# A change to a kernel

A Trainium2 kernel in raw Bass. Each change is traced through the code before it is run; then its result is given, and at the end why.

## The inputs

From the reference program:

~~~python
kernel_name = 'mk_xattn_seq_d1_seqx_r2_13e2b8'
_drawn_inputs = setup_inputs
def setup_inputs(seed: int=0):
    np.random.seed(seed)
    _w = jnp.asarray
    def _rec_inputs():
        import jax
        import jax.numpy as jnp
        _rk = jax.random.key(seed)
        x = -0.0002928 + 1 * jax.random.normal(jax.random.fold_in(_rk, 1), (8, 1024, 512), jnp.float32)
        _lenS = 1024 - jax.random.randint(jax.random.fold_in(_rk, 7), (8,), 0, max(1, 1024 // 4) + 1, jnp.int32)
        _lenS2 = 64 - jax.random.randint(jax.random.fold_in(_rk, 8), (8,), 0, max(1, 64 // 4) + 1, jnp.int32)
        _ctx_1024P = jax.random.normal(jax.random.fold_in(_rk, 11), (8, 16, 512), jnp.float32)
        _ctx_1024c = jax.random.dirichlet(jax.random.fold_in(_rk, 511), 0.3 * jnp.ones((16,), jnp.float32), (8, 64))
        _ctx_1024t = jnp.einsum('bsk,bkd->bsd', _ctx_1024c, _ctx_1024P)
        _ctx_1024t = _ctx_1024t * jax.lax.rsqrt(jnp.mean(jnp.square(_ctx_1024t)) + 1e-12) * 0.953939
        ctx_1024 = -1.39393e-06 + 0.999914 * (_ctx_1024t + 0.3 * jax.random.normal(jax.random.fold_in(_rk, 611), (8, 64, 512), jnp.float32))
        return (x, ctx_1024)
    x, ctx_1024 = _rec_inputs()
    def _L0_xattn_setup():
        import jax, jax.numpy as jnp
        import numpy as np
        D_MODEL = 512
        NUM_HEADS = 16
        D_K = D_MODEL // NUM_HEADS
        LN_EPS = 1e-05
        key = jax.random.key(seed)
        ks = jax.random.split(key, 9)
        B, S = (2, 1024)
        scale = 1.0 / np.sqrt(D_MODEL)
        return {'query': jax.random.normal(ks[0], (B, S, D_MODEL), jnp.float32), 'key': jax.random.normal(ks[1], (B, S, D_MODEL), jnp.float32), 'value': jax.random.normal(ks[2], (B, S, D_MODEL), jnp.float32), 'w_q': jax.random.normal(ks[3], (D_MODEL, D_MODEL), jnp.float32) * scale, 'w_k': jax.random.normal(ks[4], (D_MODEL, D_MODEL), jnp.float32) * scale, 'w_v': jax.random.normal(ks[5], (D_MODEL, D_MODEL), jnp.float32) * scale, 'w_o': jax.random.normal(ks[6], (D_MODEL, D_MODEL), jnp.float32) * scale, 'b_o': jnp.zeros((D_MODEL,), jnp.float32), 'ln_gamma': jnp.ones((D_MODEL,), jnp.float32), 'ln_beta': jnp.zeros((D_MODEL,), jnp.float32)}
    _L0_xattn_all = _L0_xattn_setup()
    _L0_xattn_in = {k: v for k, v in _L0_xattn_all.items() if k in ('w_q', 'w_k', 'w_v', 'w_o', 'b_o', 'ln_gamma', 'ln_beta')}
    del _L0_xattn_all
    return {'x': x, 'ctx_1024': ctx_1024, 'L0_xattn_w_q': _L0_xattn_in['w_q'], 'L0_xattn_w_k': _L0_xattn_in['w_k'], 'L0_xattn_w_v': _L0_xattn_in['w_v'], 'L0_xattn_w_o': _L0_xattn_in['w_o'], 'L0_xattn_b_o': _L0_xattn_in['b_o'], 'L0_xattn_ln_gamma': _L0_xattn_in['ln_gamma'], 'L0_xattn_ln_beta': _L0_xattn_in['ln_beta']}
def setup_inputs(seed=0):
    import zlib
    import numpy as np
    out = dict(_drawn_inputs(seed))
    spreads = {'L0_xattn_b_o': (0.0, 0.1),
     'L0_xattn_ln_gamma': (1.0, 0.2),
     'L0_xattn_ln_beta': (0.0, 0.1)}
    factors = {}
    for name, (base, spread) in spreads.items():
        noise = np.random.default_rng([zlib.crc32(name.encode()), seed]).standard_normal(out[name].shape)
        drawn = base * np.exp(spread * noise) if base else spread * noise
        out[name] = jnp.asarray(drawn.astype(out[name].dtype))
    for name, factor in factors.items():
        out[name] = (out[name] * factor).astype(out[name].dtype)
    return out
~~~

## The kernel

This version passes the check below.

~~~python
from collections import namedtuple
from contextlib import ExitStack
import concourse.bass as bass
from concourse import mybir
Step = namedtuple("Step", "c odd batch split stage1 stage2 output next_keys next_values")
def cross_attention_kernel(nc, xT, x, ctxT, wqT, wkT, wvT, woT, b_o, gamma, beta, out):
    fp32, fp32r = mybir.dt.float32, mybir.dt.float32r
    ALU, ACT, AX = mybir.AluOpType, mybir.ActivationFunctionType, mybir.AxisListType
    P = 128
    DM, ROWS = xT.shape
    CTX_ROWS = ctxT.shape[1]
    BATCHES, HEADS = 8, 16
    KEYS = CTX_ROWS // BATCHES
    DK = DM // HEADS
    KT = DM // P
    CHUNK = 512
    CHUNKS = ROWS // CHUNK
    G = KT
    HG = HEADS // G
    PAIRS = HG // 2
    TH = G * HG
    TILES = CHUNKS * G
    LAST = 4
    SCALE = float(DK) ** -0.5
    EPS = 1e-5
    assert CHUNKS == 2 * BATCHES and G == CHUNK // P and 2 * KEYS == P and KT * P == DM
    def step_of(c, odd, batch, whole=False):
        if whole:
            return Step(c, odd, batch, True, True, True, True, not odd, odd)
        return Step(c, odd, batch, 0 <= c + 2 < CHUNKS, 0 <= c + 1 < CHUNKS, 0 <= c < CHUNKS,
                    0 <= c - 1 < CHUNKS, not odd and 0 <= batch + 1 < BATCHES, odd and 0 <= batch < BATCHES)
    def all_slots(slot):
        def quarters(eng_step, before):
            for g in range(G):
                slot(eng_step, g, before if g == 0 else eng_step, (g - 1) % G)
        return quarters
    def all_steps(eng, slot):
        quarters = all_slots(slot)
        def fixed(c):
            return step_of(c, c % 2, (c + 1) // 2)
        for c in range(-2, 3):
            quarters(fixed(c), fixed(c - 1))
        with eng.Fori(1, BATCHES - 2) as i:
            even, odd = step_of(2 * i, 0, i, whole=True), step_of(2 * i + 1, 1, i + 1, whole=True)
            quarters(odd, even)
            quarters(step_of(2 * i + 2, 0, i + 1, whole=True), odd)
        for c in range(CHUNKS - 3, CHUNKS + 1):
            quarters(fixed(c), fixed(c - 1))
        slot(fixed(CHUNKS + 1), 0, fixed(CHUNKS), G - 1)
    def last_tile(st, g):
        return isinstance(st.c, int) and 4 * (st.c - 1) + g >= TILES - LAST
    def wait(eng, sem, value):
        if not isinstance(value, int) or value > 0:
            eng.wait_ge(sem, value)
    xT_v = xT.rearrange("(k p) n -> k p n", p=P)
    ctxT_v, wqT_v, wkT_v, wvT_v, woT_v = (
        a.rearrange("(k p) n -> k p n", p=P) for a in (ctxT, wqT, wkT, wvT, woT))
    with ExitStack() as ctx:
        def sb(name, shape, dt, stack=ctx):
            return stack.enter_context(nc.sbuf_tensor(name, shape, dt))
        def sem(name):
            return ctx.enter_context(nc.semaphore(name))
        wq_hi, wq_lo = sb("wq_hi", [P, KT, DM], fp32r), sb("wq_lo", [P, KT, DM], fp32r)
        wo_hi, wo_lo = sb("wo_hi", [P, KT, DM], fp32r), sb("wo_lo", [P, KT, DM], fp32r)
        keys_hi, keys_lo = sb("keys_hi", [P, G, CTX_ROWS], fp32r), sb("keys_lo", [P, G, CTX_ROWS], fp32r)
        values = sb("values", [P, BATCHES, HEADS // 2, DK], fp32)
        kbd_hi, kbd_lo = sb("kbd_hi", [P, G, HG * KEYS], fp32r), sb("kbd_lo", [P, G, HG * KEYS], fp32r)
        vbd_hi, vbd_lo = sb("vbd_hi", [P, G, PAIRS * P], fp32r), sb("vbd_lo", [P, G, PAIRS * P], fp32r)
        bias_row, gamma_row, beta_row = (sb(n, [P, DM], fp32) for n in ("bias_row", "gamma_row", "beta_row"))
        ident = sb("ident", [P, P], fp32)
        minus_half = sb("minus_half", [P, 1], fp32)
        xT_raw = sb("xT_raw", [P, KT, CHUNK], fp32)
        x_hi, x_lo = sb("x_hi", [P, 2, KT, CHUNK], fp32r), sb("x_lo", [P, 2, KT, CHUNK], fp32r)
        q_hi, q_lo = sb("q_hi", [P, 2, CHUNK], fp32r), sb("q_lo", [P, 2, CHUNK], fp32r)
        shifted = sb("shifted", [P, TH, KEYS], fp32)
        row_max, row_sum, row_inv = (sb(n, [P, TH], fp32) for n in ("row_max", "row_sum", "row_inv"))
        pT_hi, pT_lo = sb("pT_hi", [P, PAIRS, CHUNK], fp32r), sb("pT_lo", [P, PAIRS, CHUNK], fp32r)
        x_raw = sb("x_raw", [P, 2, DM], fp32)
        stats = sb("stats", [P, 2, 6], fp32)
        mean_var = sb("mean_var", [P, 2, 2], fp32)
        neg_mean, var_eps, rstd, shift = (sb(n, [P, 2], fp32) for n in ("neg_mean", "var_eps", "rstd", "shift"))
        with ExitStack() as first:
            wk_raw, wq_raw, ctx_raw, wv_raw, wo_raw = (
                sb(n, [P, KT, DM], fp32, first) for n in ("wk_raw", "wq_raw", "ctx_raw", "wv_raw", "wo_raw"))
        c_hi, c_lo = [None, None], [None, None]
        for odd in range(2):
            c_hi[odd] = sb(f"c_hi{odd}", [P, G, CHUNK], fp32r)
            c_lo[odd] = sb(f"c_lo{odd}", [P, G, CHUNK], fp32r)
        z = sb("z", [P, 2, DM], fp32)
        y = sb("y", [P, 2, DM], fp32)
        probs = sb("probs", [P, G, G, HG * KEYS], fp32)
        def ps(name, banks):
            return ctx.enter_context(nc.psum_tensor(name, [P, banks, 512], fp32))
        ps_q, ps_s, ps_t, ps_c, ps_o = ps("ps_q", 2), ps("ps_s", 2), ps("ps_t", 2), ps("ps_c", 1), ps("ps_o", 1)
        ps_k = [ps_q[:, 0, :], ps_q[:, 1, :], ps_s[:, 0, :], ps_s[:, 1, :]]
        ps_v = [ps_t[:, 0, :], ps_t[:, 1, :], ps_o[:, 0, :], ps_o[:, 0, :]]
        def output_bank(c, g):
            return ps_q[:, 0, :] if isinstance(c, int) and c >= CHUNKS - 1 and g % 2 else ps_o[:, 0, :]
        ctx_loaded, wk_loaded, wv_loaded, wq_loaded, wo_loaded = (
            [sem(f"{n}_loaded{k}") for k in range(KT)] for n in ("ctx", "wk", "wv", "wq", "wo"))
        rows_loaded = sem("rows_loaded")
        xT_loaded = [sem(f"xT_loaded{k}") for k in range(KT)]
        x_loaded = [sem(f"x_loaded{s}") for s in range(2)]
        y_stored = [sem(f"y_stored{s}") for s in range(2)]
        blocks_zeroed, ident_zeroed, ident_done = sem("blocks_zeroed"), sem("ident_zeroed"), sem("ident_done")
        keys_product, keys_hi_done, keys_lo_done = sem("keys_product"), sem("keys_hi_done"), sem("keys_lo_done")
        values_product, values_done = sem("values_product"), sem("values_done")
        wq_hi_done, wq_lo_done, wo_hi_done, wo_lo_done = (
            sem(n) for n in ("wq_hi_done", "wq_lo_done", "wo_hi_done", "wo_lo_done"))
        x_hi_done, x_lo_done = sem("x_hi_done"), sem("x_lo_done")
        q_product, q_hi_done, q_lo_done = sem("q_product"), sem("q_hi_done"), sem("q_lo_done")
        kbd_done, vbd_hi_done, vbd_lo_done = sem("kbd_done"), sem("vbd_hi_done"), sem("vbd_lo_done")
        scores_done, max_done, shifted_done, exp_done = (
            sem(n) for n in ("scores_done", "max_done", "shifted_done", "exp_done"))
        sum_done, inv_done, probs_done = sem("sum_done"), sem("inv_done"), sem("probs_done")
        pT_done, pT_hi_done, pT_lo_done = sem("pT_done"), sem("pT_hi_done"), sem("pT_lo_done")
        c_product, c_hi_done, c_lo_done = sem("c_product"), sem("c_hi_done"), sem("c_lo_done")
        o_product, biased_done, z_done = sem("o_product"), sem("biased_done"), sem("z_done")
        stats_done, mean_var_done, moments_done = sem("stats_done"), sem("mean_var_done"), sem("moments_done")
        rstd_done, shift_done, normed_done, scaled_done, y_done = (
            sem(n) for n in ("rstd_done", "shift_done", "normed_done", "scaled_done", "y_done"))
        last_scaled_done, last_y_done = sem("last_scaled_done"), sem("last_y_done")
        def value_blocks(t, half, g):
            return t[64 * half:64 * half + 64, g, :].rearrange("p (x c) -> p x c", c=64)[
                :, 0:4:3, DK * half:DK * half + DK]
        block = ctx.enter_context(nc.Block())
        @block.sync
        def _(sp):
            for k in range(KT):
                sp.dma_start(ctx_raw[:, k, :], ctxT_v[k, :, :]).then_inc(ctx_loaded[k], 16)
            for k in range(KT):
                sp.dma_start(xT_raw[:, k, :], xT_v[k, :, 0:CHUNK]).then_inc(xT_loaded[k], 16)
            for k in range(KT):
                sp.dma_start(wv_raw[:, k, :], wvT_v[k, :, :]).then_inc(wv_loaded[k], 16)
            for row, src in ((bias_row, b_o), (gamma_row, gamma), (beta_row, beta)):
                sp.dma_start(row[:, :], src.partition_broadcast(P)).then_inc(rows_loaded, 16)
            for s in range(2):
                sp.dma_start(x_raw[:, s, :], x[s * P:(s + 1) * P, :]).then_inc(x_loaded[s], 16)
            for k in range(KT):
                sp.dma_start(wo_raw[:, k, :], woT_v[k, :, :]).then_inc(wo_loaded[k], 16)
            def slot(st, g, before, gb):
                c = st.c
                tile = 4 * (c - 1) + g
                if (st.output or before.output) and (not isinstance(c, int) or 1 < tile < TILES - LAST + 2):
                    wait(sp, y_done, tile - 1)
                    sp.dma_start(out[bass.ds(P * (tile - 2), P), :], y[:, g % 2, :]).then_inc(y_stored[g % 2], 16)
                if st.output and (not isinstance(c, int) or tile + 2 < TILES):
                    wait(sp, biased_done, tile + 1)
                    sp.dma_start(x_raw[:, g % 2, :], x[bass.ds(P * (tile + 2), P), :]
                                 ).then_inc(x_loaded[g % 2], 16)
                if st.split and (not isinstance(c, int) or c + 3 < CHUNKS):
                    wait(sp, x_lo_done, 4 * (c + 2) + g + 1)
                    sp.dma_start(xT_raw[:, g, :], xT_v[g, :, bass.ds(CHUNK * (c + 3), CHUNK)]
                                 ).then_inc(xT_loaded[g], 16)
            all_steps(sp, slot)
            for n in range(LAST):
                sp.wait_ge(last_y_done, n + 1)
                tile = TILES - LAST + n
                sp.dma_start(out[P * tile:P * (tile + 1), :], y[:, tile % 2, :]).then_inc(y_stored[tile % 2], 16)
            for s in range(2):
                sp.wait_ge(y_stored[s], 16 * TILES // 2)
        @block.tensor
        def _(pe):
            for g in range(G):
                for k in range(KT):
                    if g == 0:
                        pe.wait_ge(wk_loaded[k], 16)
                        pe.wait_ge(ctx_loaded[k], 16)
                    mm = nc.tensor.matmul(ps_k[g], wk_raw[:, k, g * P:(g + 1) * P], ctx_raw[:, k, :],
                                          start=(k == 0), stop=(k == KT - 1))
                mm.then_inc(keys_product, 1)
            def project_values(first, count):
                for b2, k in (divmod(n, KT) for n in range(first, first + count)):
                    if b2 == 3 and k == 0:
                        pe.wait_ge(values_done, 3)
                    pe.wait_ge(wv_loaded[k], 16)
                    mm = nc.tensor.matmul(ps_v[b2], ctx_raw[:, k, b2 * P:(b2 + 1) * P], wv_raw[:, k, :],
                                          start=(k == 0), stop=(k == KT - 1))
                    if k == KT - 1:
                        mm.then_inc(values_product, 1)
            def three_passes(dst, pairs, first=True, last=True):
                passes = [p for (l_hi, l_lo), (r_hi, r_lo) in pairs
                          for p in ((l_lo, r_hi), (l_hi, r_lo), (l_hi, r_hi))]
                for n, (lhs, rhs) in enumerate(passes):
                    mm = nc.tensor.matmul(dst, lhs, rhs, start=(first and n == 0),
                                          stop=(last and n == len(passes) - 1))
                return mm
            def slot(st, g, before, gb):
                c = st.c
                if st.stage1:
                    n = 4 * (c + 1) + g
                    par = 1 - st.odd
                    if g == 0:
                        wait(pe, x_lo_done, n + 4)
                        if isinstance(c, int) and c == -1:
                            pe.wait_ge(wq_lo_done, KT)
                    if isinstance(c, int) and c == -1:
                        pe.wait_ge(keys_lo_done, g + 1)
                    wait(pe, q_lo_done, n - 1)
                    three_passes(ps_q[:, g % 2, :], [
                        ((wq_hi[:, k, g * P:(g + 1) * P], wq_lo[:, k, g * P:(g + 1) * P]),
                         (x_hi[:, par, k, :], x_lo[:, par, k, :])) for k in range(KT)]).then_inc(q_product, 1)
                if isinstance(c, int) and c == -1:
                    project_values(2 * g, 2)
                if st.stage2:
                    n = 4 * c + g
                    wait(pe, probs_done, n + 1)
                    wait(pe, pT_lo_done, n)
                    if isinstance(c, int) and c == 0 and g == 0:
                        pe.wait_ge(ident_done, 1)
                        pe.wait_ge(values_done, 2)
                    for pair in range(PAIRS):
                        for t in range(G):
                            mm = nc.tensor.transpose(ps_t[:, pair, t * P:(t + 1) * P],
                                                     probs[:, g, t, pair * P:(pair + 1) * P], ident[:, :])
                    mm.then_inc(pT_done, 1)
                if isinstance(c, int) and c == 0:
                    project_values(8 + 2 * g, 1)
                if st.output:
                    n = 4 * (c - 1) + g
                    par = 1 - st.odd
                    if g == 0:
                        wait(pe, c_lo_done, n + 3)
                        if isinstance(c, int) and c == 1:
                            pe.wait_ge(wo_lo_done, KT)
                    if isinstance(c, int) and c == 1 and g == 0:
                        pe.wait_ge(values_done, 4)
                    if isinstance(c, int) and c >= CHUNKS - 1 and (c, g) != (CHUNKS - 1, 0):
                        pe.wait_ge(z_done, n - 1)
                        pe.wait_ge(q_lo_done, 4 * CHUNKS)
                    else:
                        wait(pe, z_done, n)
                    groups = [((c_hi[par][:, k, g * P:(g + 1) * P], c_lo[par][:, k, g * P:(g + 1) * P]),
                               (wo_hi[:, k, :], wo_lo[:, k, :])) for k in range(KT)]
                    three_passes(output_bank(c, g), groups[:-1], last=False)
                    if g == 0:
                        wait(pe, c_lo_done, n + 4)
                    three_passes(output_bank(c, g), groups[-1:], first=False).then_inc(o_product, 1)
                if st.stage1:
                    n = 4 * (c + 1) + g
                    wait(pe, q_lo_done, n + 1)
                    if st.odd:
                        wait(pe, kbd_done, 4 * st.batch + g + 1)
                    wait(pe, shifted_done, n)
                    for t in range(G):
                        rows = slice(t * P, (t + 1) * P)
                        mm = three_passes(ps_s[:, t // 2, (t % 2) * HG * KEYS:(t % 2 + 1) * HG * KEYS], [
                            ((q_hi[:, g % 2, rows], q_lo[:, g % 2, rows]),
                             (kbd_hi[:, g, :], kbd_lo[:, g, :]))])
                    mm.then_inc(scores_done, 1)
                if isinstance(c, int) and c == 0:
                    project_values(9 + 2 * g, 1)
                if st.stage2:
                    n = 4 * c + g
                    wait(pe, pT_lo_done, n + 1)
                    wait(pe, c_lo_done, n)
                    if not st.odd:
                        wait(pe, vbd_lo_done, 4 * st.batch + g + 1)
                    three_passes(ps_c[:, 0, :], [
                        ((vbd_hi[:, g, pair * P:(pair + 1) * P], vbd_lo[:, g, pair * P:(pair + 1) * P]),
                         (pT_hi[:, pair, :], pT_lo[:, pair, :])) for pair in range(PAIRS)]).then_inc(c_product, 1)
            all_steps(pe, slot)
        @block.scalar
        def _(act):
            def to_hi(dst, src):
                return nc.scalar.activation(dst, src, ACT.Copy)
            for k in range(KT):
                act.dma_start(wk_raw[:, k, :], wkT_v[k, :, :]).then_inc(wk_loaded[k], 16)
            for k in range(KT):
                act.dma_start(wq_raw[:, k, :], wqT_v[k, :, :]).then_inc(wq_loaded[k], 16)
            for k in range(KT):
                act.wait_ge(wq_loaded[k], 16)
                to_hi(wq_hi[:, k, :], wq_raw[:, k, :]).then_inc(wq_hi_done, 1)
            def enter_values(batch, c, g):
                wait(act, c_product, 4 * c + g + 1)
                if isinstance(c, int) and c == -1:
                    act.wait_ge(values_done, 1)
                for half in range(2):
                    src = values[64 * half:64 * half + 64, bass.ds(batch, 1), PAIRS * g:PAIRS * (g + 1), :]
                    last = to_hi(value_blocks(vbd_hi, half, g), src.rearrange("p b r d -> p (b r) d"))
                last.then_inc(vbd_hi_done, 1)
            def slot(st, g, before, gb):
                c, cb = st.c, before.c
                if before.stage2:
                    if gb == 0:
                        wait(act, o_product, 4 * (cb - 1))
                    wait(act, c_product, 4 * cb + gb + 1)
                    to_hi(c_hi[before.odd][:, gb, :], ps_c[:, 0, :]).then_inc(c_hi_done, 1)
                if st.split:
                    wait(act, xT_loaded[g], 16 * (c + 3))
                    if g == 0:
                        wait(act, q_product, 4 * c + 4)
                    to_hi(x_hi[:, st.odd, g, :], xT_raw[:, g, :]).then_inc(x_hi_done, 1)
                if isinstance(c, int) and c == -2:
                    act.wait_ge(keys_product, g + 1)
                    to_hi(keys_hi[:, g, :], ps_k[g]).then_inc(keys_hi_done, 1)
                if st.stage1:
                    n = 4 * (c + 1) + g
                    wait(act, scores_done, n - 1)
                    wait(act, q_product, n + 1)
                    to_hi(q_hi[:, g % 2, :], ps_q[:, g % 2, :]).then_inc(q_hi_done, 1)
                if before.stage1:
                    n = 4 * (cb + 1) + gb
                    wait(act, pT_done, n - 3)
                    wait(act, shifted_done, n + 1)
                    nc.scalar.activation(probs[:, gb, :, :].rearrange("p t (h k) -> p (t h) k", k=KEYS),
                                         shifted[:, :, :], ACT.Exp, scale=SCALE).then_inc(exp_done, 1)
                if st.stage2:
                    wait(act, c_product, 4 * c + g)
                    wait(act, pT_done, 4 * c + g + 1)
                    to_hi(pT_hi[:, :, :], ps_t[:, :, :]).then_inc(pT_hi_done, 1)
                if before.output and not last_tile(before, gb):
                    n = 4 * (cb - 1) + gb
                    s = gb % 2
                    wait(act, shift_done, n + 1)
                    wait(act, y_stored[s], 16 * (2 * (cb - 1) + gb // 2))
                    nc.scalar.activation(y[:, s, :], z[:, s, :], ACT.Identity, bias=shift[:, s:s + 1],
                                         scale=rstd[:, s:s + 1]).then_inc(normed_done, 1)
                if before.next_keys:
                    wait(act, scores_done, 4 * (cb + 1) + gb + 1)
                    if isinstance(cb, int) and cb == -2:
                        act.wait_ge(keys_lo_done, gb + 1)
                        act.wait_ge(blocks_zeroed, 4)
                    for whole, bd in ((keys_hi, kbd_hi), (keys_lo, kbd_lo)):
                        for j in range(HG):
                            rows = slice(DK * j, DK * j + DK)
                            last = to_hi(bd[rows, gb, KEYS * j:KEYS * (j + 1)],
                                         whole[rows, gb, bass.ds(KEYS * (before.batch + 1), KEYS)].bitcast(fp32))
                    last.then_inc(kbd_done, 1)
                if isinstance(c, int) and c in (-1, 0) and g % 2:
                    b2 = 2 * (c + 1) + g // 2
                    act.wait_ge(values_product, b2 + 1)
                    for b in range(2):
                        for half in range(2):
                            src = ps_v[b2][KEYS * b:KEYS * (b + 1), :].rearrange(
                                "p (r h d) -> p r h d", h=2, d=DK)[:, :, half, :]
                            last = nc.scalar.activation(
                                values[64 * half:64 * half + 64, 2 * b2 + b, :, :], src, ACT.Copy)
                    last.then_inc(values_done, 1)
                if before.next_values:
                    enter_values(before.batch, cb, gb)
                if isinstance(c, int) and c == 0:
                    act.wait_ge(wo_loaded[g], 16)
                    to_hi(wo_hi[:, g, :], wo_raw[:, g, :]).then_inc(wo_hi_done, 1)
            all_steps(act, slot)
        @block.vector
        def _(dve):
            def to_lo(dst, whole, hi):
                return nc.vector.tensor_tensor(dst, whole, hi.bitcast(fp32), ALU.subtract)
            scores = ps_s[:, :, :].rearrange("p b (r k) -> p (b r) k", k=KEYS)
            for t in (kbd_hi, kbd_lo, vbd_hi, vbd_lo):
                nc.vector.memset(t[:, :, :].bitcast(fp32), 0.0).then_inc(blocks_zeroed, 1)
            for k in range(KT):
                dve.wait_ge(wq_hi_done, k + 1)
                to_lo(wq_lo[:, k, :], wq_raw[:, k, :], wq_hi[:, k, :]).then_inc(wq_lo_done, 1)
            def enter_values(batch, g):
                dve.wait_ge(vbd_hi_done, 4 * batch + g + 1)
                for half in range(2):
                    src = values[64 * half:64 * half + 64, bass.ds(batch, 1), PAIRS * g:PAIRS * (g + 1), :]
                    last = to_lo(value_blocks(vbd_lo, half, g), src.rearrange("p b r d -> p (b r) d"),
                                 value_blocks(vbd_hi, half, g))
                last.then_inc(vbd_lo_done, 1)
            def slot(st, g, before, gb):
                c, cb = st.c, before.c
                if isinstance(c, int) and c == -2:
                    dve.wait_ge(keys_hi_done, g + 1)
                    to_lo(keys_lo[:, g, :], ps_k[g], keys_hi[:, g, :]).then_inc(keys_lo_done, 1)
                if before.output:
                    dve.wait_ge(stats_done, 4 * (cb - 1) + gb + 1)
                if before.stage1:
                    dve.wait_ge(scores_done, 4 * (cb + 1) + gb + 1)
                    nc.vector.tensor_reduce(row_max[:, :], scores, axis=AX.X, op=ALU.max).then_inc(max_done, 1)
                if before.output:
                    nc.vector.bn_aggr(mean_var[:, gb % 2, :], stats[:, gb % 2, :]).then_inc(mean_var_done, 1)
                if before.stage1:
                    n = 4 * (cb + 1) + gb
                    dve.wait_ge(max_done, n + 1)
                    wait(dve, exp_done, n)
                    nc.vector.tensor_tensor(shifted[:, :, :], scores,
                                            row_max[:, :].unsqueeze(2).to_broadcast([P, TH, KEYS]),
                                            ALU.subtract).then_inc(shifted_done, 1)
                if before.output:
                    s = gb % 2
                    dve.wait_ge(mean_var_done, 4 * (cb - 1) + gb + 1)
                    nc.vector.tensor_scalar(var_eps[:, s:s + 1], mean_var[:, s, 1:2], EPS, None, ALU.add)
                    nc.vector.tensor_scalar(neg_mean[:, s:s + 1], mean_var[:, s, 0:1], -1.0, None,
                                            ALU.mult).then_inc(moments_done, 1)
                if last_tile(before, gb):
                    s = gb % 2
                    n = 4 * (cb - 1) + gb - (TILES - LAST)
                    dve.wait_ge(y_stored[s], 16 * ((TILES - LAST + n) // 2))
                    nc.vector.scalar_tensor_tensor(out=y[:, s, :], in0=z[:, s, :], scalar=mean_var[:, s, 0:1],
                                                   in1=gamma_row[:, :], op0=ALU.subtract, op1=ALU.mult
                                                   ).then_inc(last_scaled_done, 1)
                if before.stage2:
                    dve.wait_ge(c_hi_done, 4 * cb + gb + 1)
                    to_lo(c_lo[before.odd][:, gb, :], ps_c[:, 0, :], c_hi[before.odd][:, gb, :]).then_inc(c_lo_done, 1)
                if st.stage1:
                    dve.wait_ge(q_hi_done, 4 * (c + 1) + g + 1)
                    to_lo(q_lo[:, g % 2, :], ps_q[:, g % 2, :], q_hi[:, g % 2, :]).then_inc(q_lo_done, 1)
                if before.stage1:
                    n = 4 * (cb + 1) + gb
                    dve.wait_ge(exp_done, n + 1)
                    nc.vector.tensor_reduce(row_sum[:, :], probs[:, gb, :, :].rearrange(
                        "p t (h k) -> p (t h) k", k=KEYS), axis=AX.X, op=ALU.add).then_inc(sum_done, 1)
                if st.stage2:
                    dve.wait_ge(pT_hi_done, 4 * c + g + 1)
                    to_lo(pT_lo[:, :, :], ps_t[:, :, :], pT_hi[:, :, :]).then_inc(pT_lo_done, 1)
                if before.stage1:
                    n = 4 * (cb + 1) + gb
                    dve.wait_ge(sum_done, n + 1)
                    wait(dve, probs_done, n)
                    nc.vector.reciprocal(row_inv[:, :], row_sum[:, :]).then_inc(inv_done, 1)
                if before.next_values:
                    enter_values(before.batch, gb)
                if st.output:
                    n = 4 * (c - 1) + g
                    s = g % 2
                    dve.wait_ge(o_product, n + 1)
                    dve.wait_ge(biased_done, n + 1)
                    nc.vector.tensor_tensor(z[:, s, :], output_bank(c, g), z[:, s, :], ALU.add).then_inc(z_done, 1)
                    dve.wait_ge(z_done, n + 1)
                    nc.vector.bn_stats(stats[:, s, :], z[:, s, :]).then_inc(stats_done, 1)
                if last_tile(before, gb):
                    s = gb % 2
                    n = 4 * (cb - 1) + gb - (TILES - LAST)
                    dve.wait_ge(last_scaled_done, n + 1)
                    dve.wait_ge(rstd_done, TILES - LAST + n + 1)
                    nc.vector.scalar_tensor_tensor(out=y[:, s, :], in0=y[:, s, :], scalar=rstd[:, s:s + 1],
                                                   in1=beta_row[:, :], op0=ALU.mult, op1=ALU.add
                                                   ).then_inc(last_y_done, 1)
                if isinstance(c, int) and c == 0:
                    dve.wait_ge(wo_hi_done, g + 1)
                    to_lo(wo_lo[:, g, :], wo_raw[:, g, :], wo_hi[:, g, :]).then_inc(wo_lo_done, 1)
            all_steps(dve, slot)
        @block.gpsimd
        def _(pool):
            nc.gpsimd.memset(minus_half[:, :], -0.5)
            nc.gpsimd.memset(ident[:, :], 0.0).then_inc(ident_zeroed, 1)
            pool.wait_ge(ident_zeroed, 1)
            nc.gpsimd.affine_select(out=ident[:, :], in_=ident[:, :], compare_op=ALU.not_equal, fill=1.0,
                                    base=0, pattern=[[-1, P]], channel_multiplier=1).then_inc(ident_done, 1)
            pool.wait_ge(ident_done, 1)
            def add_bias(c, g):
                n = 4 * (c - 1) + g
                s = g % 2
                if isinstance(c, int) and c == 1 and g == 0:
                    pool.wait_ge(rows_loaded, 48)
                wait(pool, x_loaded[s], 16 * (2 * (c - 1) + g // 2 + 1))
                if isinstance(c, int) and n - 2 >= TILES - LAST:
                    pool.wait_ge(last_scaled_done, n - 1 - (TILES - LAST))
                else:
                    wait(pool, normed_done, n - 1)
                nc.gpsimd.tensor_tensor(z[:, s, :], x_raw[:, s, :], bias_row[:, :], ALU.add
                                        ).then_inc(biased_done, 1)
            def slot(st, g, before, gb):
                c, cb = st.c, before.c
                in_last_step = isinstance(c, int) and c == CHUNKS
                if in_last_step and g != 1:
                    add_bias(c, g)
                if st.split:
                    n = 4 * (c + 2) + g
                    pool.wait_ge(x_hi_done, n + 1)
                    nc.gpsimd.tensor_tensor(x_lo[:, st.odd, g, :], xT_raw[:, g, :],
                                            x_hi[:, st.odd, g, :].bitcast(fp32), ALU.subtract
                                            ).then_inc(x_lo_done, 1)
                if before.output:
                    n = 4 * (cb - 1) + gb
                    s = gb % 2
                    pool.wait_ge(moments_done, n + 1)
                    nc.gpsimd.tensor_tensor(rstd[:, s:s + 1], var_eps[:, s:s + 1], minus_half[:, :], ALU.pow
                                            ).then_inc(rstd_done, 1)
                if before.output and not last_tile(before, gb):
                    pool.wait_ge(rstd_done, n + 1)
                    nc.gpsimd.tensor_tensor(shift[:, s:s + 1], neg_mean[:, s:s + 1], rstd[:, s:s + 1], ALU.mult
                                            ).then_inc(shift_done, 1)
                if st.output and not in_last_step:
                    add_bias(c, g)
                if in_last_step and g == 0:
                    add_bias(c, 1)
                if before.stage1:
                    pool.wait_ge(inv_done, 4 * (cb + 1) + gb + 1)
                    part = probs[:, gb, :, :].rearrange("p t (h k) -> p (t h) k", k=KEYS)
                    nc.gpsimd.tensor_tensor(part, part, row_inv[:, :].unsqueeze(2).to_broadcast([P, TH, KEYS]),
                                            ALU.mult).then_inc(probs_done, 1)
                if before.output and not last_tile(before, gb):
                    n = 4 * (cb - 1) + gb
                    s = gb % 2
                    pool.wait_ge(normed_done, n + 1)
                    nc.gpsimd.tensor_tensor(y[:, s, :], y[:, s, :], gamma_row[:, :], ALU.mult
                                            ).then_inc(scaled_done, 1)
                    pool.wait_ge(scaled_done, n + 1)
                    nc.gpsimd.tensor_tensor(y[:, s, :], y[:, s, :], beta_row[:, :], ALU.add
                                            ).then_inc(y_done, 1)
            all_steps(pool, slot)
def kernel(x, ctx_1024, L0_xattn_w_q, L0_xattn_w_k, L0_xattn_w_v, L0_xattn_w_o, L0_xattn_b_o,
           L0_xattn_ln_gamma, L0_xattn_ln_beta):
    import numpy as np
    import concourse.bacc as bacc
    from concourse.bass_utils import run_bass_kernel_spmd
    x = np.asarray(x)
    rows = x.reshape(-1, x.shape[-1])
    ctx_rows = np.asarray(ctx_1024).reshape(-1, x.shape[-1])
    arrays = {"xT": rows.T, "x": rows, "ctxT": ctx_rows.T,
              "wqT": np.asarray(L0_xattn_w_q).T, "wkT": np.asarray(L0_xattn_w_k).T,
              "wvT": np.asarray(L0_xattn_w_v).T, "woT": np.asarray(L0_xattn_w_o).T,
              "b_o": np.asarray(L0_xattn_b_o), "gamma": np.asarray(L0_xattn_ln_gamma),
              "beta": np.asarray(L0_xattn_ln_beta)}
    arrays = {f"in_{name}": np.ascontiguousarray(a) for name, a in arrays.items()}
    nc = bacc.Bacc("TRN2", target_bir_lowering=False, num_devices=1)
    args = [nc.dram_tensor(name, a.shape, mybir.dt.from_np(a.dtype), kind="ExternalInput").ap()
            for name, a in arrays.items()]
    out = nc.dram_tensor("out", rows.shape, mybir.dt.from_np(rows.dtype), kind="ExternalOutput").ap()
    cross_attention_kernel(nc, *args, out)
    result = run_bass_kernel_spmd(nc, [arrays], core_ids=[0])
    return result.results[0]["out"].reshape(x.shape)
~~~

## The check

Each version is built for the chip and then run in the instruction-level simulator with its race detector on. The run must end, and the outputs must be finite and agree with the reference within bounds. A version can fail by a data race, a semaphore race, a deadlock, NaN or inf, wrong values, a read of memory that it has not written, or a refusal by the build. The simulator fills memory that was never written with NaN and refuses most reads of bytes that still belong to an earlier tile.

## Change 1, to the kernel above

~~~diff
--- before.py
+++ after.py
@@ -20,7 +20,7 @@
     PAIRS = HG // 2
     TH = G * HG
     TILES = CHUNKS * G
-    LAST = 4
+    LAST = 5
     SCALE = float(DK) ** -0.5
     EPS = 1e-5
     assert CHUNKS == 2 * BATCHES and G == CHUNK // P and 2 * KEYS == P and KT * P == DM
@@ -49,6 +49,8 @@
         slot(fixed(CHUNKS + 1), 0, fixed(CHUNKS), G - 1)
     def last_tile(st, g):
         return isinstance(st.c, int) and 4 * (st.c - 1) + g >= TILES - LAST
+    def last_scores(st, g):
+        return isinstance(st.c, int) and st.c == CHUNKS - 1 and g == 0
     def wait(eng, sem, value):
         if not isinstance(value, int) or value > 0:
             eng.wait_ge(sem, value)
@@ -299,7 +301,7 @@
                     wait(act, scores_done, n - 1)
                     wait(act, q_product, n + 1)
                     to_hi(q_hi[:, g % 2, :], ps_q[:, g % 2, :]).then_inc(q_hi_done, 1)
-                if before.stage1:
+                if before.stage1 and not last_scores(st, g):
                     n = 4 * (cb + 1) + gb
                     wait(act, pT_done, n - 3)
                     wait(act, shifted_done, n + 1)
@@ -309,6 +311,12 @@
                     wait(act, c_product, 4 * c + g)
                     wait(act, pT_done, 4 * c + g + 1)
                     to_hi(pT_hi[:, :, :], ps_t[:, :, :]).then_inc(pT_hi_done, 1)
+                if last_scores(st, g):
+                    n = 4 * (cb + 1) + gb
+                    wait(act, pT_done, n - 3)
+                    wait(act, shifted_done, n + 1)
+                    nc.scalar.activation(probs[:, gb, :, :].rearrange("p t (h k) -> p (t h) k", k=KEYS),
+                                         shifted[:, :, :], ACT.Exp, scale=SCALE).then_inc(exp_done, 1)
                 if before.output and not last_tile(before, gb):
                     n = 4 * (cb - 1) + gb
                     s = gb % 2
@@ -398,7 +406,7 @@
                 if st.stage1:
                     dve.wait_ge(q_hi_done, 4 * (c + 1) + g + 1)
                     to_lo(q_lo[:, g % 2, :], ps_q[:, g % 2, :], q_hi[:, g % 2, :]).then_inc(q_lo_done, 1)
-                if before.stage1:
+                if before.stage1 and not last_scores(st, g):
                     n = 4 * (cb + 1) + gb
                     dve.wait_ge(exp_done, n + 1)
                     nc.vector.tensor_reduce(row_sum[:, :], probs[:, gb, :, :].rearrange(
@@ -406,6 +414,11 @@
                 if st.stage2:
                     dve.wait_ge(pT_hi_done, 4 * c + g + 1)
                     to_lo(pT_lo[:, :, :], ps_t[:, :, :], pT_hi[:, :, :]).then_inc(pT_lo_done, 1)
+                if last_scores(st, g):
+                    n = 4 * (cb + 1) + gb
+                    dve.wait_ge(exp_done, n + 1)
+                    nc.vector.tensor_reduce(row_sum[:, :], probs[:, gb, :, :].rearrange(
+                        "p t (h k) -> p (t h) k", k=KEYS), axis=AX.X, op=ALU.add).then_inc(sum_done, 1)
                 if before.stage1:
                     n = 4 * (cb + 1) + gb
                     dve.wait_ge(sum_done, n + 1)
~~~

### Trace

1. The hunks in order.
 - `LAST = 5`: touches `last_tile`, the sp store range and final loop, the DVE `n` offsets, and the `add_bias` branch. Buffers y, z, x_raw; semaphores y_stored, last_scaled_done, last_y_done, normed_done, y_done.
 - New helper `last_scores(st, g)`: true only for int c = 15, g = 0.
 - ACT: the Exp in that slot moves from before `pT_hi` to after it (probs, shifted, pT_hi; exp_done, pT_hi_done).
 - DVE: `row_sum` in that slot moves from before `pT_lo` to after it (row_sum, probs; sum_done, pT_lo_done).

2. Sizes: CHUNKS = 16, TILES = 64, so the DVE-finished tiles are 59 to 63. Tile 59 is (c=15, g=3), and it is finished in the slot st=16, g=0 with before=15, gb=3. Every slot involved comes from `range(CHUNKS - 3, CHUNKS + 1)` or the tail, where c is an int, so the dynamic loop is unaffected.

3. Does each consumer treat tile 59 as moved? ACT's norm, pool's `shift` and pool's gamma/beta all test `not last_tile(before, gb)`: 4*14+3 = 59 >= 59, so all three are skipped. The final counts of normed_done, shift_done, scaled_done and y_done become 59. The sp store needs `1 < tile < 61`; its last is tile 60, which waits y_done 59 and stores tile 58. No wait asks for 60: at n = 60 `add_bias` tests 58 >= 59, false, and waits normed_done 59. At n = 61 it tests 59 >= 59 and waits last_scaled_done 1. At n = 62 and 63 it waits 2 and 3. The counts are consistent.

4. Does the y slot agree between writer and store? DVE uses s = gb % 2 = 1 for tile 59; the final loop uses `y[:, tile % 2, :]` with 59 % 2 = 1. Tiles 60 to 63 give 0, 1, 0, 1 on both sides. DVE waits `16 * ((59 + n) // 2)`: for 59, 16*29, and slot 1 has had tiles 1 to 57, 29 stores; for 60, 16*30, tiles 0 to 58, 30 stores; for 61, 16*30, which includes tile 59; for 62 and 63, 16*31. Each slot has one store in flight, because the next y write waits for the previous store's full count. The Trainium skill's DMA page says only the full count means all data landed, and every wait here is a full count. The ending wait of 16*32 is met by 32 stores per slot.

5. Can sp reach the store of tile 59 before DVE needs it? Tile 61's scaling (DVE slot 16, g=2) waits for that store, which sits after `all_steps(sp)`. The sp slots left: (16,0) waits y_done 59 and biased_done 61; (16,1) waits biased_done 62 to load x tile 63; (16,2), (16,3) and the tail do nothing, as tile 64 fails the bound.
 biased_done 62 comes from pool's `add_bias(c, 1)` in slot (16,0), which waits last_scaled_done 1, x_loaded for tile 61 and pool's earlier work. last_scaled_done 1 comes from DVE slot (16,0) after y_stored[1] >= 464, the store of tile 57 at sp slot (15,3). The final loop then waits last_y_done 1, given at the end of DVE slot (16,0). No cycle there.

6. Is DVE slot (16,0) itself live? Its z add for tile 60 waits biased_done 61 and o_product 61. Pool gives biased 61 at the start of slot (16,0) after normed_done 59, from ACT slot (15,3). PE's tile 60 waits z_done 59 and q_lo_done 64, both earlier. Then last_y for tile 59 waits rstd_done 60, which pool computes from moments_done 60, earlier in the same DVE slot. It closes.

7. Reuse of small buffers around tile 59. z[1] is overwritten by bias 61 after last_scaled_done 1, the last reader of z for 59; the bn_stats of 59 was waited earlier through stats_done. var_eps[1] for tile 61 is written after DVE has waited rstd_done 60, so pool has read it. neg_mean[1] for 59 is written after biased_done 60, which followed normed_done 58 and so the shift of tile 57. rstd[1] for 59 is written by pool after that same normed_done 58, so ACT has read it. For rstd[1] of tile 61, pool waits moments_done 62 from DVE, which follows last_y of 59 on that FIFO engine; moreover pool reaches that slot after last_scaled_done 2. Does completion of the rstd read rest on FIFO alone? DVE tile 61's moments follow `dve.wait_ge(z_done, ...)` and `mean_var_done` waits by instructions later than last_y, on an engine the skill calls strict FIFO.

8. gamma_row and beta_row on DVE: pool waited rows_loaded 48 before the first biased_done, which DVE waits. Operands of `scalar_tensor_tensor` are full-partition SBUF tensors with [P,1] scalars; the form is unaltered and legal for tile 59.

9. ACT hunk, slot (15,0): before = 14, gb = 3, n = 63; st.stage1 is false and st.stage2 true. New order: c_hi of 59, pT_hi of 60, Exp 63, norm of tile 55. Could pT_hi wait on Exp 63? It waits c_product 60 and pT_done 61. PE's transpose 60 waits probs_done 61 (group 60, finished in slot (14,1)) and pT_lo_done 60. None needs exp_done 64. c_product 60 is at the end of PE slot (14,3), and needs pT_lo 60 and c_lo 59.

10. Exp 63 afterward: waits pT_done 60, already passed, and shifted_done 64. DVE makes shifted 63 early in slot (15,0), after scores_done 64 and exp_done 63. It writes probs[:, 3]; transpose 60 reads probs[:, 0], and the earlier reader of probs[:, 3] is transpose 59, covered by 60.

11. DVE hunk: new order is c_lo, pT_lo 60 (waits pT_hi_done 61), row_sum (exp_done 64), reciprocal (sum_done 64, probs_done 63). ACT runs pT_hi without needing anything after DVE's c_lo, then Exp needing only shifted 64. So DVE cannot stall ACT. The semaphore counts remain 64 each, each increment in the same sequence; `n` is reassigned before each use.

12. Did anything depend on the old order? A waiter on pT_hi_done or pT_lo_done that presumed Exp 63 done would be PE or DVE. The probs users of group 63 are row_sum (exp_done 64), pool's multiply (inv_done 64) and transpose 63 (probs_done 64). shifted and ps_s have no later writer in groups; odd output tiles use ps_q[:, 0], guarded by q_lo_done 64. Pool's slot (15,0) does its bias before waiting inv_done 64, so normed_done 55 is not trapped: bias 56 needs only 55 (tile 54), from ACT slot (14,3).

13. Numerics: tile 59 becomes (z − mean)·gamma·rstd + beta, the same value as the replaced path. Forecast: it passes. The riskiest new access is DVE's write of y[:, 1] for tile 61 after the store of tile 59, closed by `dve.wait_ge(y_stored[s], 16 * ((TILES - LAST + n) // 2))`, with sp reaching that store as step 5 shows.

Verdict before the run: it passes the check (chance of passing: 95 in 100).

### Result

The version passed the check.

## Why change 1 passed

A near version deadlocked:

~~~text
DeadlockException: Deadlock detected!
simulate(): machine quiescent with 15 timeline(s) still parked — deadlock:
  Core 0: PL waits for DVE, DVE waits for SP, SP waits for PL.
  The program has branches, so an instruction said to be still to come may never run.
  Core 0: PL is stuck at I-5125 (TensorTensor, kernel.py:454): last_scaled_done (Sem173) is 2 and must be >= 3. DVE I-4531 (TensorScalarPtr, kernel.py:392) would add 1, but DVE is stuck at it; 4 more instructions would add to it.
  Core 0: DVE is stuck at I-4531 (TensorScalarPtr, kernel.py:392): y_stored1 (Sem128) is 448 and must be >= 464. SP I-437 (DMACopy, kernel.py:159) would add 16, but comes 1 instruction after I-435, where 
~~~

From that version to this one (the hunks that bear on the fault; 5 others are left out):

~~~diff
--- before.py
+++ after.py
@@ -21,5 +21,5 @@
     TH = G * HG
     TILES = CHUNKS * G
-    LAST = 7
+    LAST = 5
     SCALE = float(DK) ** -0.5
     EPS = 1e-5
~~~

The change could most easily have broken in the ring sync, vector, gpsimd, and `LAST = 5` keeps that ring open.

The final `last_y_done` loop follows `all_steps(sp, slot)`. The last blocking wait before it comes at tile 61, where loading x for tile 63 needs `biased_done` 62. That increment is `add_bias` with n = 61, which waits `last_scaled_done` for `n - 1 - (TILES - LAST)`.

With 5 this asks for 61 - 1 - 59 = 1, tile 59's scaling. The scaling waits `y_stored[1]` at 16*29 = 464, completed by tile 57's store. In-loop stores run while `tile < TILES - LAST + 2` = 61, so tile 57 is stored at sp tile 59, before the wait. Tile 61 needs the store of 59, reached afterwards.

With `LAST = 7` the same expression asks for 61 - 1 - 57 = 3, again tile 59. In-loop stores then stop at tile 58, which stores 56, so tile 57's store falls in the final loop behind the wait. The message shows this: `last_scaled_done` 2 of 3, `y_stored1` 448 (28 stores) of 464, DVE waiting for SP and SP for PL. The line on I-435 is cut off; likely it is that x load.

The deciding rule comes from the code: each queue runs its waits in program order.

On a chip. No chip run of this version is shown, and a pass in the simulator leaves that open.

The trace in hindsight. The forecast was right. Step 5 decided it: it asked whether sp could reach the late store, followed `biased_done` 62 back to `last_scaled_done` 1, and placed the store of tile 57 at sp slot (15,3). Step 4 supplied the matching store counts, 29 for tile 59 and 30 for tiles 60 and 61. The pass settles, in the simulator, the doubts over the moved Exp and `row_sum` (steps 9 to 12) and over reuse of the small buffers (step 7).

To carry over. When a constant moves work from a loop to a tail that runs after it on a queue, recompute the last waits left in the loop and check that none needs, through other engines, a store that has moved to the tail.
